# A change to a kernel

A Trainium2 kernel in raw Bass. Each change is traced through the code before it is run; then its result is given, and at the end why.

## The inputs

From the reference program:

~~~python
kernel_name = 'mk_flamingo_gated_d1_seqx_r8_e6acc1'
~~~

The reference program's inputs, by name, type and shape:

~~~text
x: float32 [16, 56, 128]
ctx_1024: float32 [16, 1500, 128]
mask_BxS2_bf1: bool [16, 1500]
g_xattn: float32 [1]
g_ffn: float32 [1]
L0_xattn_ln1_s: float32 [128]
L0_xattn_ln1_b: float32 [128]
L0_xattn_lnc_s: float32 [128]
L0_xattn_lnc_b: float32 [128]
L0_xattn_Wq: float32 [128, 1024]
L0_xattn_Wkv: float32 [128, 2048]
L0_xattn_null_kv: float32 [2, 64]
L0_xattn_Wo: float32 [1024, 128]
L0_xattn_lno_s: float32 [128]
L0_xattn_lno_b: float32 [128]
L0_ffn_wr: float32 [128, 8]
L0_ffn_br: float32 [8]
L0_ffn_w1: float32 [8, 128, 512]
L0_ffn_b1: float32 [8, 512]
L0_ffn_w2: float32 [8, 512, 128]
L0_ffn_b2: float32 [8, 128]
~~~

## The kernel

This version passes the check below. Parts that the changes do not touch are left out, as marked.

~~~python
import concourse.bass as bass
from concourse import mybir
from contextlib import ExitStack
def gated_cross_attention_moe_kernel(nc, x, ctx, mask, cols, rows, Wq, Wkv, Wo, wr, w1, b1, w2, b2,
                                     ident_f32, ident_f16, out):
    fp32, fp16 = mybir.dt.float32, mybir.dt.float16
    ALU = mybir.AluOpType
    ACT = mybir.ActivationFunctionType
    AX = mybir.AxisListType.X
    B, NQ, D = x.shape
    NKEY = ctx.shape[1]
    INNER = Wq.shape[1]
    H = 16
    DH = INNER // H
    NP = H // 2
    E, _, F = w1.shape
    FC = F // 128
    NC = 12
    CK = NKEY // NC
    R = H * NQ
    HR = R // 2
    RT = R // 128
# ... lines 23 to 28 stand in the diff
    GT = NT // 2
# ... lines 30 to 35 stand in the diff
    SHIFT = 10 * 0.6931471805599453
    MASKED = 60000.0
    MASK_BIAS = 1.0e37
# ... lines 39 to 41 left out
    r_dram = nc.dram_tensor("r_scratch", (2, R), fp32, kind="Internal").ap()
    es = ExitStack()
    with es:
        def sb(name, shape, dt=fp32):
            return es.enter_context(nc.sbuf_tensor(name, shape, dt))
        def sem(name):
            return es.enter_context(nc.semaphore(name))
        raw = sb("raw", [CK, 2, NC, D])
        zf = sb("zf", [CK, NC, D])
        z_hi = sb("z_hi", [128, 2, NC, D], fp16)
        z_lo = sb("z_lo", [128, 2, NC, D], fp16)
        zh, zl = z_hi[0:CK], z_lo[0:CK]
        zTh = sb("zTh", [D, 2, NC, 128], fp16)
        zTl = sb("zTl", [D, 2, NC, 128], fp16)
        qh = sb("qh", [D, 2, R], fp16)
# ... lines 57 to 62 left out
        mcol = sb("mcol", [CK, B, NC], fp16)
        mb = sb("mb", [CK, 2, NC])
        Af = sb("Af", [D, R])
        Rb = sb("Rb", [D, R])
# ... lines 67 to 73 left out
        st = sb("st", [CK, NC, 6])
        mu = sb("mu", [CK, NC])
        rs = sb("rs", [CK, NC])
        tmp1 = sb("tmp1", [CK, NC])
# ... lines 78 to 85 stand in the diff
        P07 = sb("P07", [128, 2, RT])
        S7 = sb("S7", [128, RT])
        tot7 = sb("tot7", [128, RT])
        R7 = sb("R7", [128, RT])
# ... lines 90 to 93 left out
        rowbias = sb("rowbias", [D, 1])
# ... lines 95 to 141 left out
        S = es.enter_context(nc.psum_tensor("S", [128, 4, 512], fp32))
        A = es.enter_context(nc.psum_tensor("A", [128, 2, 512], fp32))
        X = es.enter_context(nc.psum_tensor("X", [128, 2, 512], fp32))
# ... lines 145 to 157 left out
        s7_in = sem("s7_in")
        null_in = sem("null_in")
# ... lines 160 to 188 left out
        sim_done = sem("sim_done")
        hi_done = sem("hi_done")
        e_done = sem("e_done")
        lo_done = sem("lo_done")
        pv_done = sem("pv_done")
        a_copied = sem("a_copied")
        zth_in = [sem("zth_in_first"), sem("zth_in_second")]
        ztl_in = [sem("ztl_in_first"), sem("ztl_in_second")]
        q_ready = sem("q_ready")
        qhi_done = sem("qhi_done")
        qlo_done = sem("qlo_done")
# ... lines 200 to 206 stand in the diff
        mt_ready = sem("mt_ready")
        slot_done = sem("slot_done")
        stats_done = sem("stats_done")
        zc_done = sem("zc_done")
        mb_done = sem("mb_done")
# ... lines 212 to 217 stand in the diff
        y_done = sem("y_done")
        wsplit = sem("wsplit")
        tanh_done = sem("tanh_done")
# ... lines 221 to 238 left out
        class Chain:
            def __init__(self, s, wait_ge):
                self.sem, self.wait_ge, self.base, self.n = s, wait_ge, 0, 0
            def wait(self):
                self.wait_ge(self.sem, self.base + self.n)
            def link(self, ins):
                ins.then_inc(self.sem, 1)
                self.n += 1
                self.wait()
        def waiter(eng, gate):
            def wait_ge(s, value):
                eng.wait_ge(s, value)
                if not isinstance(value, int):
                    eng.sem_inc(gate, 1)
# ... lines 253 to 256 left out
        EXPERTS_SPLIT = {0: (0, 1), 1: (2, 3), B - 2: (4, 5), B - 1: (6, 7)}
        EXPERTS_LOADED = {0: (2, 3), 1: (4, 5), B - 2: (6, 7)}
        def flags(b):
            return dict(main=b >= 0, prep=b + 1 < B, znext=b + 2 < B, load=b + 3 < B,
# ... lines 261 to 266 stand in the diff
        def iterate(eng, body, last):
            for b in (-1, 0, 1):
                body(b, b % 2, flags(b))
# ... lines 270 to 272 left out
            for b in range(last, B):
# ... lines 274 to 276 left out
        def _(sp):
            sp.dma_start(x_s[:, :, :], x_v).then_inc(ld_x, 16)
            sp.dma_start(Wq_s, Wq).then_inc(ld_wq, 16)
            sp.dma_start(raw[:, 0], ctx_v[0]).then_inc(ld_ctx[0], 16)
            sp.dma_start(Wkv_s[:, 0:INNER], Wkv[:, 0:INNER]).then_inc(ld_wk, 16)
            with nc.allow_non_contiguous_dma("the mask's 12-byte runs"):
                sp.dma_start(mask_s[:, :, :], mask.rearrange("b (p c) -> p b c", c=NC)).then_inc(ld_m, 16)
            sp.dma_start(Wkv_s[:, INNER:2 * INNER], Wkv[:, INNER:2 * INNER]).then_inc(ld_wv, 16)
            sp.dma_start(raw[:, 1], ctx_v[1]).then_inc(ld_ctx[1], 16)
            sp.dma_start(Wo_s[:, :, :], Wo.rearrange("(t p) n -> p t n", p=128)).then_inc(ld_wo, 16)
            sp.dma_start(rows_s[:, :], rows.partition_broadcast(TT)).then_inc(ld_f, 16)
            for dst, src in ((wr_s[:, :], wr), (b1_s[:, :], b1.rearrange("e (f p) -> (e f) p", p=128)),
                             (b2_s[:, :], b2)):
                sp.dma_start(dst, src).then_inc(ld_f, 16)
            def load_expert(e):
                if e >= 2:
                    sp.wait_ge(wsplit, e - 1)
                sp.dma_start(wst[:, e % 2, 0, :], w1[e]).then_inc(ld_we[e % 2], 16)
                sp.dma_start(wst[:, e % 2, 1, :].rearrange("p (f d) -> p f d", d=D),
                             w2[e].rearrange("(f p) d -> p f d", p=128)).then_inc(ld_we[e % 2], 16)
            load_expert(0)
            load_expert(1)
# ... lines 299 to 326 stand in the diff
                    wait_ge(r_out, 16 * b)
                    if f["b_ge2"]:
# ... lines 329 to 334 stand in the diff
                for e in f["wload"]:
                    load_expert(e)
            sp.wait_ge(split1_done, 1)
            turn(0, 0)
            sp.wait_ge(split2_done, 1)
            turn(0, 1)
            move_null(0, 0)
# ... lines 342 to 348 stand in the diff
            sp.wait_ge(r_out, 16 * b)
            sp.wait_ge(an_done, b - 1)
            sp.dma_start(Rb[:, :], r_dram[0:1, :].partition_broadcast(128)).then_inc(rb_in, 16)
            for g in range(NG):
                sp.wait_ge(fin_done, g + 1)
                sp.dma_start(out_v[:, g * GT:(g + 1) * GT, :], xn[:, g * GT:(g + 1) * GT, :]).then_inc(out_done, 16)
            sp.wait_ge(out_done, 16 * NG)
        @block.gpsimd
        def _(pool):
            wait_ge = waiter(pool, pool_gate)
            ch = Chain(pool_step, wait_ge)
            def ln_small(s, m, r, t1, t2, eps, done=None, gain=1.0):
# ... lines 361 to 366 left out
                ch.link(pool.tensor_tensor(t2, s[:, :, 2], s[:, :, 5], ALU.add))
                ch.link(pool.tensor_tensor(t2, t1, t2, ALU.add))
                ch.link(pool.tensor_scalar(t1, t2, gain / D, 0.0, ALU.mult, ALU.add))
                ins = pool.tensor_tensor(r, t1, mhalf[0:m.shape[0], 0:n], ALU.pow)
                ins.then_inc(done, 1) if done else ch.link(ins)
            def wide(v):
                return v.unsqueeze(2).broadcast_to([CK, NC, D])
            def znorm():
                ln_small(st[:, :, :], mu[:, :], rs[:, :], tmp1[:, :], tmp2[:, :], 1e-6)
            def centre(p):
                ins = pool.tensor_tensor(zf[:, :, :], raw[:, p], wide(mu[:, :]), ALU.subtract)
                ins.then_inc(zc_done, 1)
                return ins
# ... lines 380 to 389 stand in the diff
                    wait_ge(hi_done, n + 1)
                else:
                    ch.link(ins)
                pool.tensor_tensor(lo, z, hi, ALU.subtract).then_inc(done, 1)
            def normalise(u):
                ch.link(pool.tensor_tensor(An[:, :, :], Af[:, :].rearrange("d (h n) -> d h n", n=NQ),
# ... lines 396 to 401 stand in the diff
                ch.link(pool.tensor_scalar(w, w, W_SCALE, 0.0, ALU.mult, ALU.add))
# ... lines 403 to 409 stand in the diff
            for e in range(E):
                pool.memset(erow[:, e:e + 1], float(e - E))
            ch.link(pool.memset(rowmask[:, :], 1.0 / W_SCALE))
            ch.link(pool.memset(rowmask[0:1, :], 0.0))
            ch.link(pool.memset(rowbias[:, :], 0.0))
            ch.link(pool.memset(rowbias[0:1, :], -1.0))
# ... lines 416 to 422 left out
            pool.tensor_tensor(rs[:, :], tmp1[:, :], mhalf[0:CK, 0:NC], ALU.pow).then_inc(c0_rs, 1)
            def halves(i, cs):
                pool.wait_ge(xt_copied, i + 1)
                ch.link(pool.tensor_scalar(xTh[:, cs], xT[:, cs], 1.0, 0.0, ALU.mult, ALU.add))
                pool.tensor_tensor(xTl[:, cs], xT[:, cs], xTh[:, cs], ALU.subtract).then_inc(xhl_done, 1)
            halves(0, slice(0, GTOK))
# ... lines 429 to 455 stand in the diff
                if f["tail"]:
                    wait_ge(rb_in, 16 * b)
# ... lines 458 to 468 stand in the diff
            PER = 1 + LN_STEPS + 1 + 2 + 2
            body(-1, 1, flags(-1))
# ... lines 471 to 476 stand in the diff
            with pool.Fori(2, B - 3, 2) as i:
                ch.base, ch.n = PER * i - 2 * PER + n0, 0
                body(i, 0, STEADY[0])
                assert ch.n == PER
                body(i + 1, 1, STEADY[1])
                assert ch.n == 2 * PER
            ch.base, ch.n = 0, n0 + (B - 4) * PER
# ... lines 484 to 489 stand in the diff
            pool.wait_ge(x8_small, 4)
            ts = slice(GT, NT)
            y, x1, xn1 = y_s[:, ts, :], x_s[:, ts, :], xn[:, ts, :]
# ... lines 493 to 497 left out
            ch.link(pool.tensor_tensor(y, y, tiles(mu8[:, 0:GT]), ALU.subtract))
            ch.link(pool.tensor_tensor(y, y, tiles(rs8[:, 0:GT]), ALU.mult))
            ch.link(pool.tensor_tensor(y, y, features(lno_s), ALU.mult))
            ch.link(pool.tensor_tensor(y, y, features(lno_b), ALU.add))
            ch.link(pool.tensor_tensor(y, y, tiles(gates[:, 0:1].broadcast_to([TT, GT])), ALU.mult))
            pool.tensor_tensor(x1, x1, y, ALU.add).then_inc(x1_done, 1)
# ... lines 504 to 506 left out
            pool.tensor_tensor(xn1, xn1, tiles(rs8[:, 0:GT]), ALU.mult).then_inc(xt_in, 1)
            halves(3, slice(GTOK, NTOK))
        @block.scalar
        def _(act):
            act.dma_start(cols_s[:, :], cols).then_inc(ld_cols, 16)
            act.dma_start(idf[:, :], ident_f32).then_inc(ld_idf, 16)
            act.dma_start(idh[:, :], ident_f16).then_inc(ld_idh, 16)
            for s in range(6):
                dst = (WqT, WkT, WvT)[s // 2]
                act.wait_ge(wt_ready, s + 1)
                act.activation(dst[:, 4 * (s % 2):4 * (s % 2) + 4, :].rearrange("p t d -> p (t d)"),
                               X[:, s % 2, :], ACT.Copy,
                               scale=ATT_SCALE * W_SCALE if s < 2 else 1.0).then_inc(wt_copied, 1)
            def xt_copy(i, scale, bias):
                act.wait_ge(xt_ready, i + 1)
                act.activation(xT[:, (i % 2) * GTOK:(i % 2 + 1) * GTOK], (A[:, i] if i < 2 else X[:, 1])[:, 0:GTOK],
                               ACT.Identity, scale=scale, bias=bias).then_inc(xt_copied, 1)
# ... lines 524 to 526 left out
            for s in range(4):
                h0 = 8 * (s // 2) + s % 2
                act.wait_ge(g_ready, s + 1)
                act.activation(Gh[:, h0:h0 + 7:2, :], S[:, s, :].rearrange("p (t d) -> p t d", d=D),
                               ACT.Copy).then_inc(ghi_done, 1)
            def scores_of(c):
                return S[0:CK, 2 * (c % 2):2 * (c % 2) + 2, 0:HR]
            def exps(b, c, p):
                s = scores_of(c)
                act.wait_ge(sim_done, NC * b + c + 1)
                if not (isinstance(b, int) and NC * b + c < PB):
                    act.wait_ge(pv_done, NC * b + c + 1 - PB)
                if c == 0:
                    act.wait_ge(mb_done, b + 1)
                act.activation(s, s, ACT.Exp, bias=mb[:, p, c:c + 1]).then_inc(e_done, 1)
            def exps_hi(b, c):
                act.wait_ge(e_done, NC * b + c + 1)
                act.activation(Ph[:, c % PB, :].rearrange("p (a r) -> p a r", a=2), scores_of(c),
                               ACT.Copy).then_inc(hi_done, 1)
            def value_copy(k):
                h0 = 8 * (k // 2) + k % 2
                act.wait_ge(m_ready, k + 1)
                act.activation(M[:, h0:h0 + 7:2, :], A[:, k % 2, :].rearrange("p (t d) -> p t d", d=D),
                               ACT.Copy, scale=W_SCALE).then_inc(m_copied, 1)
            def queries(n, p, j):
                query_hi(n, p, j, X[:, j, 0:HR])
                if j == 0:
                    act.wait_ge(null_in, 16 * n)
                null_scores(j, X[0:1, j, 0:HR])
            def query_hi(n, p, j, bank):
                act.wait_ge(q_ready, 2 * n + j + 1)
# ... lines 558 to 565 stand in the diff
                    exp_slot = (f["main"] and c + 2 < NC) or (f["prep"] and c + 2 >= NC)
                    shifts_early = c == 9 and f["prep"] and f["main"]
                    queries_early = c >= 10 and f["znext"] and f["main"] and (f["y"] or c == 11)
                    if c == 11 and not f["main"]:
                        queries(b + 2, p, 1)
                    if exp_slot:
                        exps(*ahead(b, c), p if c + 2 < NC else np_)
                    if shifts_early:
                        shifts(nb, np_)
# ... lines 575 to 578 left out
                    if c == 9 and not f["main"]:
                        shifts(nb, np_)
                    if c == 10 and not f["main"]:
                        act.wait_ge(nv_ready, 1)
                        act.activation(NVb[:, :], A[0:TT, 0, 0:D], ACT.Copy).then_inc(m_copied, 1)
                        act.wait_ge(b1_ready, 1)
                        act.activation(b1T[:, :], A[:, 1, 0:E * FC], ACT.Copy).then_inc(b1_copied, 1)
                    if c == 10 and f["znext"] and not queries_early:
# ... lines 587 to 592 stand in the diff
                act.wait_ge(mt_ready, nb + 1)
                act.activation(qh[0:1, np_, :].rearrange("o (r t) -> o r t", t=RT),
                               X[0:1, :, :].rearrange("o a r -> o (a r)")[:, 0:R]
                               .rearrange("o (t r) -> o r t", t=RT), ACT.Copy).then_inc(slot_done, 1)
# ... lines 597 to 602 stand in the diff
            for j in range(2):
                null_scores(j, S[0:1, 2 + j, 0:HR])
            for k in range(1, 4):
# ... lines 606 to 611 left out
            with act.Fori(2, B - 3, 2) as i:
                body(i, 0, STEADY[0])
                body(i + 1, 1, STEADY[1])
            body(B - 2, 0, flags(B - 2))
            body(B - 1, 1, flags(B - 1))
            def hidden(g):
# ... lines 618 to 620 left out
                act.activation(s, s, ACT.Gelu, scale=1.0 / W_SCALE,
                               bias=b1T[:, FC * (n % E) + f:FC * (n % E) + f + 1]).then_inc(gf_done, 1)
# ... lines 623 to 625 left out
                act.activation(gh[:, n % 2, f, :], s, ACT.Copy).then_inc(gh_done, 1)
            def one_hot_copy(g):
                act.wait_ge(ohT_ready, g + 1)
                act.activation(onehT[:, g * GT:(g + 1) * GT, :].rearrange("e t n -> e (t n)"), X[0:E, 1, 0:GTOK],
                               ACT.Copy).then_inc(ohT_copied, 1)
            def bias2_copy(g):
# ... lines 632 to 634 left out
                act.activation(b2s[:, :, :].rearrange("p t d -> p (t d)"), X[0:TT, 1, :],
                               ACT.Copy).then_inc(b2_copied, 1)
# ... lines 637 to 649 left out
        def _(dve):
# ... lines 651 to 672 left out
            def mask_columns():
# ... lines 674 to 677 left out
                dve.tensor_scalar(mcol[:, :, :], maskf[:, :, :], 1.0 - MASKED, MASKED, ALU.mult,
                                  ALU.add).then_inc(mask_ready, 1)
            def g_low(s):
                h0 = 8 * (s // 2) + s % 2
                dve.wait_ge(ghi_done, s + 1)
                dve.tensor_tensor(Gl[:, h0:h0 + 7:2, :], S[:, s, :].rearrange("p (t d) -> p t d", d=D),
                                  Gh[:, h0:h0 + 7:2, :], ALU.subtract).then_inc(glo_done, 1)
            def halves():
                dve.wait_ge(xt_copied, 3)
                ch.link(dve.tensor_copy(xTh[:, 0:GTOK], xT[:, 0:GTOK]))
                dve.tensor_tensor(xTl[:, 0:GTOK], xT[:, 0:GTOK], xTh[:, 0:GTOK], ALU.subtract).then_inc(xhl_done, 1)
# ... lines 689 to 698 left out
            ch.link(dve.tensor_tensor(tmp2[:, :], tmp1[:, :], tmp2[:, :], ALU.add))
            dve.tensor_scalar(tmp1[:, :], tmp2[:, :], 1.0 / D, None, ALU.mult).then_inc(c0_var, 1)
            ch.link(dve.tensor_tensor(mu[:, :], st[:, :, 1], st[:, :, 4], ALU.add))
            ch.link(dve.tensor_scalar(mu[:, :], mu[:, :], 0.5, None, ALU.mult))
            apply_norm(0, xn[:, :, :], x_s[:, :, :], NT, xt_in)
            dve.wait_ge(wt_copied, 4)
            dve.tensor_scalar(WkT[:, :, 0], WkT[:, :, 0], -1.0, nk_c, ALU.mult, ALU.add).then_inc(fold_k, 1)
            dve.tensor_tensor(zf[:, :, :], raw[:, 0], wide12(mu[:, :]), ALU.subtract).then_inc(zc_done, 1)
            mask_columns()
            dve.wait_ge(wt_copied, 6)
            dve.tensor_scalar(WvT[:, :, 0], WvT[:, :, 0], nv_c, None, ALU.subtract).then_inc(fold_v, 1)
            dve.wait_ge(zc_done, 1)
            dve.wait_ge(c0_rs, 1)
# ... lines 712 to 720 stand in the diff
            for i in range(2, 4):
                g_low(i)
            dve.wait_ge(ld_ctx[1], 16)
            stats(st, raw[:, 1], NC, stats_done)
            def residual(step):
                ts = slice(0, GT)
                y = y_s[:, ts, :]
                if step == 0:
                    dve.wait_ge(x8_small, 2)
                    ch.link(dve.tensor_tensor(y, y, wide8(mu8[:, 0:GT], GT), ALU.subtract))
                if step == 1:
                    ch.link(dve.tensor_tensor(y, y, wide8(rs8[:, 0:GT], GT), ALU.mult))
# ... lines 733 to 741 left out
            def tokens():
# ... lines 743 to 745 left out
                dve.tensor_tensor(xn[:, ts, :], xn[:, ts, :], wide8(rs8[:, 0:GT], GT), ALU.mult).then_inc(xt_in, 1)
            def route(g):
# ... lines 748 to 751 left out
                dve.tensor_tensor(scg, X[0:TT, 1, 0:GT * E].rearrange("p (t e) -> p t e", e=E),
                                  br_r.unsqueeze(1).broadcast_to([TT, GT, E]), ALU.add).then_inc(sc_copied, 1)
                dve.wait_ge(sc_copied, g + 1)
                ch.link(dve.reduce_max(scm[:, ts], scg, AX))
                ch.link(dve.tensor_tensor(eq, scg, scm[:, ts].unsqueeze(2).broadcast_to([TT, GT, E]), ALU.is_equal))
                ch.link(dve.tensor_tensor(eq, eq, erow_w, ALU.mult))
                ch.link(dve.tensor_reduce(esel[:, ts], eq, AX, ALU.min))
                ch.link(dve.tensor_tensor(oh, erow_w, esel[:, ts].unsqueeze(2).broadcast_to([TT, GT, E]), ALU.is_equal))
                dve.tensor_scalar(onehs[:, ts, :], oh, 1.0 / W_SCALE, None, ALU.mult).then_inc(oneh_done, 1)
            def sub(b, c):
                k = c % PB
                dve.wait_ge(hi_done, NC * b + c + 1)
# ... lines 764 to 773 stand in the diff
                dst = y_s[:, :, :].rearrange("p t d -> p (t d)")
                lo_ = (b - 2) * (D // 2)
                v = dst[:, lo_:lo_ + D] if isinstance(b, int) else dst[:, bass.ds(lo_, D)]
                dve.scalar_tensor_tensor(v, X[0:TT, bank, 0:D], 1.0 / W_SCALE, NVb[:, :], ALU.mult,
                                         ALU.add).then_inc(y_done, 2)
            def queries(n, p, j, banks=X):
                dve.wait_ge(null_done, 2 * n + j + 1)
                dve.scalar_tensor_tensor(ql[:, p, j * HR:(j + 1) * HR], banks[:, j, 0:HR], rowmask[:, 0:1],
                                         qh[:, p, j * HR:(j + 1) * HR], ALU.mult,
                                         ALU.subtract).then_inc(qlo_done, 1)
            def a_copy(b, b_ge1):
                dve.wait_ge(pv_done, NC * b + NC)
                if b_ge1:
                    dve.wait_ge(an_done, b)
                dve.tensor_copy(Af[:, :].rearrange("d (a r) -> d a r", a=2), A[:, :, 0:HR]).then_inc(a_copied, 1)
            def context_stats(n, p, ks, ld_value):
                if ks[0] == 0:
                    dve.wait_ge(zc_done, n)
                    dve.wait_ge(ld_ctx[p], ld_value)
                for k in ks:
# ... lines 794 to 823 stand in the diff
                    if c == 9 and f["load"]:
                        context_stats(b + 3, 1 - p, range(HC), 16 * ((b - p) // 2 + 2 + p) if isinstance(b, int)
                                      else (b - p) * 8 + 32 + 16 * p)
                    if (f["main"] and c + 2 < NC) or (f["prep"] and c + 2 >= NC):
# ... lines 828 to 837 stand in the diff
                            stats(st8, y_s[:, 0:GT, :], GT, x8_stats)
                        if 2 <= c <= 4:
                            residual(2 * (c - 2))
                            residual(2 * (c - 2) + 1)
                        if c == 7:
                            tokens()
                        if c == 9:
# ... lines 845 to 866 stand in the diff
            def gather(n, t):
                k, e = GT * n + t, n % E
                tile = (n // E) * GT + t
                dve.wait_ge(ye_ready, k + 1)
                if e == 0:
                    dve.tensor_scalar(moe[:, tile, :], YB[k % 3], onehs[:, tile, e:e + 1], None,
                                      ALU.mult).then_inc(ye_done, 1)
                else:
                    dve.wait_ge(ye_done, k - GT + 1)
                    dve.scalar_tensor_tensor(moe[:, tile, :], YB[k % 3], onehs[:, tile, e:e + 1], moe[:, tile, :],
                                             ALU.mult, ALU.add).then_inc(ye_done, 1)
            def low(g):
                n, f = divmod(g, FC)
                dve.wait_ge(gh_done, g + 1)
                dve.tensor_tensor(gl[n % 2][:, f, :], S[:, g % 4, 0:GTOK], gh[:, n % 2, f, :],
                                  ALU.subtract).then_inc(gl_done, 1)
            def finish(g):
                ts = slice(g * GT, (g + 1) * GT)
                dve.wait_ge(ye_done, GT * E * (g + 1))
                dve.wait_ge(b2_copied, g + 1)
                dve.tensor_tensor(moe[:, ts, :], moe[:, ts, :], b2s[:, :, :], ALU.add).then_inc(moe_fin, 1)
                dve.wait_ge(moe_fin, g + 1)
                dve.scalar_tensor_tensor(xn[:, ts, :], moe[:, ts, :], gates[:, 1:2], x_s[:, ts, :], ALU.mult,
                                         ALU.add).then_inc(fin_done, 1)
            for g in range(NG * E * FC):
                if g == 2:
                    a_copy(B - 1, True)
                low(g)
# ... lines 895 to 901 stand in the diff
                    stats(st8, y_s[:, GT:NT, :], GT, x8_stats)
                if g == X1_DVE:
# ... lines 904 to 913 left out
        def _(pe):
            mm = pe.matmul
# ... lines 916 to 952 left out
            def value_step(k):
                if k < 16:
                    s, i = divmod(k, 4)
                    if i == 0:
                        pe.wait_ge(*((xt_copied, s + 1) if s < 2 else (m_copied, s - 1)))
                    ins = head_product(s, i, WvT, Wo_s, A[:, s % 2, :])
                    if i == 3:
                        ins.then_inc(m_ready, 1)
                elif k < 16 + NP:
                    t = k - 16
                    if t == 0:
                        pe.wait_ge(m_copied, 3)
                    ins = mm(A[0:TT, 0, 0:D], nvrep[:, :], Wo_s[:, t, :], start=(t == 0), stop=(t == NP - 1))
                    if t == NP - 1:
                        ins.then_inc(nv_ready, 1)
                else:
                    pe.wait_ge(ld_f, 16 * 4)
                    pe.wait_ge(m_copied, 4)
                    pe.transpose(A[:, 1, 0:E * FC], b1_s[:, :], idf[0:E * FC, 0:E * FC]).then_inc(b1_ready, 1)
            def sim(b, c, p):
                if c == 0:
                    pe.wait_ge(slot_done, b + 1)
                    pe.wait_ge(qlo_done, 2 * b + 2)
                    for half in range(2):
                        pe.wait_ge(zth_in[half], 16 * b + 16)
                        pe.wait_ge(ztl_in[half], 16 * b + 16)
                if not (isinstance(b, int) and NC * b + c < 2):
                    pe.wait_ge(lo_done, NC * b + c - 1)
                for n, (z, q) in enumerate(((zTh, qh), (zTh, ql), (zTl, qh))):
                    for a in range(2):
                        ins = mm(S[:, 2 * (c % 2) + a, 0:HR], z[:, p, c, :], q[:, p, a * HR:(a + 1) * HR],
                                 start=(n == 0), stop=(n == 2))
                ins.then_inc(sim_done, 1)
            def pv(b, c, p, b_ge1, half):
                if c == 0 and half == 0:
                    if b_ge1:
                        pe.wait_ge(a_copied, b)
# ... lines 990 to 1003 left out
                if half == 1:
                    ins.then_inc(pv_done, 1)
            def queries(n, p, j, n_ge1, banks=X):
                if n_ge1 and j == 0:
                    pe.wait_ge(slot_done, n)
                xh, xl = (v[:, n * NQ:(n + 1) * NQ] if isinstance(n, int) else v[:, bass.ds(n * NQ, NQ)]
                          for v in (xTh, xTl))
                for i in range(H // 2):
                    h = j * (H // 2) + i
                    o = banks[:, j, i * NQ:(i + 1) * NQ]
                    mm(o, Gh[:, h, :], xh, start=True, stop=False)
                    mm(o, Gh[:, h, :], xl, start=False, stop=False)
                    ins = mm(o, Gl[:, h, :], xh, start=False, stop=True)
# ... lines 1017 to 1042 stand in the diff
                if c == 8 and part == 2:
                    pe.wait_ge(mneg_done, nb + 1)
                    for t in range(RT):
                        ins = mm(X[0:1, t // 4, (t % 4) * 128:(t % 4 + 1) * 128], mneg[:, t:t + 1], idh[:, :],
                                 start=True, stop=True)
                    ins.then_inc(mt_ready, 1)
                    if not f["main"]:
                        for k in range(16, 17 + NP):
                            value_step(k)
                if c == 10 and part >= 1 and f["znext"]:
                    queries(b + 2, p, part - 1, True)
            def project(b, bank):
                pe.wait_ge(an_done, b)
# ... lines 1056 to 1062 left out
            def body(b, p, f):
                for c in range(NC):
# ... lines 1065 to 1087 left out
                    if c == NC - 1 and f["y"]:
                        if f["znext"]:
                            pe.wait_ge(qlo_done, 2 * b + 5)
# ... lines 1091 to 1111 left out
            def up(g):
                n, f = divmod(g, FC)
                e = n % E
                if g < 4:
                    pe.wait_ge(lo_done, NC * B - 1 + g // 2)
# ... lines 1117 to 1127 left out
            def down(n, t):
                k, e, p = GT * n + t, n % E, n % 2
                if k == 0:
                    pe.wait_ge(a_copied, B)
# ... lines 1132 to 1147 left out
            pe.wait_ge(split1_done, 1)
# ... lines 1149 to 1158 left out
            for k in range(NG * E * GT):
# ... lines 1160 to 1167 left out
                if k == XT_PE:
                    pe.wait_ge(y_done, B)
# ... lines 1170 to 1204 left out
~~~

## The check

Each version is built for the chip and then run in the instruction-level simulator with its race detector on. The run must end, and the outputs must be finite and agree with the reference within bounds. A version can fail by a data race, a semaphore race, a deadlock, NaN or inf, wrong values, a read of memory that it has not written, or a refusal by the build. The simulator fills memory that was never written with NaN and refuses most reads of bytes that still belong to an earlier tile.

## Change 1, to the kernel above

~~~diff
--- before.py
+++ after.py
@@ -23,6 +23,7 @@
     KC = NC // 3
     KB = KC * CK
     NMX = 3 * RT
+    NPR = (NMX + 1) // 2
     TT = 2 * NQ
     NT = B // 2
     NTOK = B * NQ
@@ -30,6 +31,7 @@
     NG = 2
     GTOK = GT * TT
     HC = NC // 2
+    ZC = 8
     PB = 4
     ATT_SCALE = float(H) ** -0.5
     W_SCALE = 64.0
@@ -78,8 +80,7 @@
         tmp2 = sb("tmp2", [CK, NC])
         mhalf = sb("mhalf", [128, NC])
         nullrow = sb("nullrow", [1, R])
-        null7 = sb("null7", [128, 2, RT])
-        mx4 = sb("mx4", [128, RT, 4])
+        mx4 = sb("mx4", [128, 2, 4, RT])
         shift0 = sb("shift0", [128, 1])
         mneg = sb("mneg", [128, RT], fp16)
         t7 = sb("t7", [128, RT])
@@ -200,7 +201,6 @@
         null_done = sem("null_done")
         mx_ready = sem("mx_ready")
         mx_red = sem("mx_red")
-        ns_done = sem("ns_done")
         mneg_done = sem("mneg_done")
         t7_done = sem("t7_done")
         p0_done = sem("p0_done")
@@ -212,6 +212,7 @@
         split1_done = sem("split1_done")
         split2h_done = sem("split2h_done")
         split2_done = sem("split2_done")
+        tot_done = sem("tot_done")
         r_done = sem("r_done")
         an_done = sem("an_done")
         y_ready = sem("y_ready")
@@ -261,6 +262,11 @@
                         tail=b >= 1, b_ge2=b >= 2, y=b >= 2 and b % 2 == 0, t0y=b >= 3 and b % 2 == 1,
                         prev=b >= 0, wexp=EXPERTS_SPLIT.get(b, ()), wload=EXPERTS_LOADED.get(b, ()),
                         group=b == B - 1)
+        PAIRS = {0: (0,), 1: (1,), 2: (2,), 3: (3, 4), 4: (5,), 5: (6, 7), 6: (8,), 7: (9, 10)}
+        def pair(i):
+            return range(2 * i, min(2 * i + 2, NMX))
+        def pair_banks(b, i):
+            return S[:, 0:2] if isinstance(b, int) and b < 0 and i % 2 else X
         STEADY = [flags(4), flags(5)]
         for f_ in STEADY:
             f_["load"] = True
@@ -299,28 +305,25 @@
             wait_ge = waiter(sp, sp_gate)
             def move_null(n, p):
                 wait_ge(null_done, 2 * n + 2)
-                sp.dma_start(null7[:, p, :], nullrow[0:1, :].rearrange("o (r t) -> o r t", t=RT)).then_inc(null_in, 16)
+                sp.dma_start(mx4[:, p, 3, :], nullrow[0:1, :].rearrange("o (r t) -> o r t", t=RT)).then_inc(null_in, 16)
             def turn(p, half):
-                cs = slice(half * HC, (half + 1) * HC)
+                cs = slice(0, ZC) if half == 0 else slice(ZC, NC)
                 for z, zT, landed in ((z_hi, zTh, zth_in), (z_lo, zTl, ztl_in)):
                     sp.dma_start_transpose(zT[:, p, cs, :],
                                            z[:, p, cs, :].rearrange("p c d -> p (c d)")).then_inc(landed[half], 16)
             def body(b, p, f):
-                if f["prep"] and f["main"]:
-                    wait_ge(sim_done, NC * b)
-                    wait_ge(split1_done, b + 2)
-                    turn(1 - p, 0)
-                    wait_ge(split2_done, b + 2)
-                    turn(1 - p, 1)
+                if f["tail"]:
+                    wait_ge(a_copied, b)
+                    if f["b_ge2"]:
+                        wait_ge(tot_done, b - 1)
+                    sp.dma_start(S7[:, :], Af[0:1, :].rearrange("o (r t) -> o r t", t=RT)).then_inc(s7_in, 16)
                 if f["load"]:
                     wait_ge(zc_done, b + 2)
                     wait_ge(stats_done, b + 2)
                     sp.dma_start(raw[:, 1 - p], ctx_v[b + 3]).then_inc(ld_ctx[1 - p], 16)
-                if f["tail"]:
-                    wait_ge(a_copied, b)
-                    if f["b_ge2"]:
-                        wait_ge(r_done, b - 1)
-                    sp.dma_start(S7[:, :], Af[0:1, :].rearrange("o (r t) -> o r t", t=RT)).then_inc(s7_in, 16)
+                if f["prep"] and f["main"]:
+                    wait_ge(split2_done, b + 2)
+                    turn(1 - p, 1)
                 if f["tail"]:
                     wait_ge(r_done, b)
                     sp.dma_start(r_dram[0, :].rearrange("(r t) -> r t", t=RT), R7[:, :]).then_inc(r_out, 16)
@@ -329,6 +332,10 @@
                         wait_ge(an_done, b - 1)
                     sp.dma_start(Rb[:, :], r_dram[0:1, :].partition_broadcast(128)).then_inc(rb_in, 16)
                 if f["znext"]:
+                    if f["main"]:
+                        wait_ge(sim_done, NC * b + NC)
+                    wait_ge(split1_done, b + 3)
+                    turn(p, 0)
                     if f["main"]:
                         wait_ge(t7_done, b + 1)
                     move_null(b + 2, p)
@@ -342,7 +349,7 @@
             iterate(sp, body, B - 4)
             b = B
             sp.wait_ge(a_copied, b)
-            sp.wait_ge(r_done, b - 1)
+            sp.wait_ge(tot_done, b - 1)
             sp.dma_start(S7[:, :], Af[0:1, :].rearrange("o (r t) -> o r t", t=RT)).then_inc(s7_in, 16)
             sp.wait_ge(r_done, b)
             sp.dma_start(r_dram[0, :].rearrange("(r t) -> r t", t=RT), R7[:, :]).then_inc(r_out, 16)
@@ -380,10 +387,11 @@
             def scale():
                 ch.link(pool.tensor_tensor(zf[:, :, :], zf[:, :, :], wide(rs[:, :]), ALU.mult))
             def split(n, p, c0, done, hi_done=None):
-                cols = mcol[:, n, c0:c0 + HC] if isinstance(n, int) else \
-                    mcol[:, :, :].rearrange("p b c -> p (b c)")[:, bass.ds(n * NC + c0, HC)]
-                ch.link(pool.tensor_copy(zh[:, p, c0:c0 + HC, 0], cols))
-                hi, lo, z = zh[:, p, c0:c0 + HC, 1:D], zl[:, p, c0:c0 + HC, 1:D], zf[:, c0:c0 + HC, 1:D]
+                c1 = NC if c0 else ZC
+                cols = mcol[:, n, c0:c1] if isinstance(n, int) else \
+                    mcol[:, :, :].rearrange("p b c -> p (b c)")[:, bass.ds(n * NC + c0, c1 - c0)]
+                ch.link(pool.tensor_copy(zh[:, p, c0:c1, 0], cols))
+                hi, lo, z = zh[:, p, c0:c1, 1:D], zl[:, p, c0:c1, 1:D], zf[:, c0:c1, 1:D]
                 ins = pool.tensor_scalar(hi, z, 1.0, 0.0, ALU.mult, ALU.add)
                 if hi_done:
                     ins.then_inc(hi_done, 1)
@@ -396,6 +404,17 @@
                                            Rb[:, :].rearrange("d (h n) -> d h n", n=NQ), ALU.mult))
                 ch.link(pool.tensor_scalar(Anh[:, :, u, :], An[:, :, :], 1.0, 0.0, ALU.mult, ALU.add))
                 pool.tensor_tensor(Anl[:, :, u, :], An[:, :, :], Anh[:, :, u, :], ALU.subtract).then_inc(an_done, 1)
+            def total(n, p):
+                wait_ge(s7_in, 16 * (n + 1))
+                wait_ge(p0_done, n + 1)
+                if not (isinstance(n, int) and n < 1):
+                    wait_ge(r_done, n)
+                pool.tensor_tensor(tot7[:, :], S7[:, :], P07[:, p, :], ALU.add).then_inc(tot_done, 1)
+            def null_exponent(n, p):
+                wait_ge(mneg_done, n + 1)
+                if not (isinstance(n, int) and n < 1):
+                    wait_ge(p0_done, n)
+                pool.tensor_tensor(t7[:, :], mneg[:, :], mx4[:, p, 3, :], ALU.add).then_inc(t7_done, 1)
             def split_expert(e):
                 w = wst[:, e % 2]
                 pool.wait_ge(ld_we[e % 2], 32 * (e // 2 + 1))
@@ -403,7 +422,7 @@
                 ch.link(pool.tensor_scalar(wh[:, e], w, 1.0, 0.0, ALU.mult, ALU.add))
                 pool.tensor_tensor(wl[:, e], w, wh[:, e], ALU.subtract).then_inc(wsplit, 1)
             ch.link(pool.memset(mhalf[:, :], -0.5))
-            ch.link(pool.memset(shift0[:, :], SHIFT - 1.0))
+            ch.link(pool.memset(shift0[:, :], SHIFT))
             ch.link(pool.memset(z_hi[96:128], 0.0))
             ch.link(pool.memset(z_lo[96:128], 0.0))
             pool.memset(zl[:, :, :, 0:1], 0.0)
@@ -429,27 +448,27 @@
             halves(1, slice(GTOK, NTOK))
             pool.wait_ge(mask_ready, 1)
             pool.wait_ge(z0_done, 1)
-            split(0, 0, HC, split2_done, split2h_done)
+            split(0, 0, ZC, split2_done, split2h_done)
             pool.tensor_copy(mb[:, 0, :], mbias[:, 0, :]).then_inc(mb_done, 1)
             def body(b, p, f):
                 if f["prep"] and f["main"]:
                     if f["tail"]:
                         wait_ge(pv_done, NC * b)
                         wait_ge(e_done, NC * b)
-                    split(b + 1, 1 - p, HC, split2_done, split2h_done)
+                    split(b + 1, 1 - p, ZC, split2_done, split2h_done)
                     rows = mbias[:, b + 1, :] if isinstance(b, int) else \
                         mbias[:, :, :].rearrange("p b c -> p (b c)")[:, bass.ds((b + 1) * NC, NC)]
                     pool.tensor_copy(mb[:, 1 - p, :], rows).then_inc(mb_done, 1)
                 if f["znext"]:
                     wait_ge(stats_done, b + 3)
                     znorm()
+                if f["tail"]:
+                    total(b - 1, 1 - p)
+                if f["znext"]:
                     wait_ge(split2_done, b + 2)
                     centre(p)
                     wait_ge(zc_done, b + 3)
                     scale()
-                    if f["main"]:
-                        wait_ge(pv_done, NC * b + HC)
-                    split(b + 2, p, 0, split1_done)
                 if f["group"]:
                     ln_tiles(1, 1e-6, GT)
                     ln_tiles(2, 1e-5, GT)
@@ -458,11 +477,12 @@
                     if f["b_ge2"] and p == 1:
                         wait_ge(y_ready, b - 1)
                     normalise(1 - p)
-                if f["prep"]:
-                    wait_ge(mneg_done, b + 2)
-                    if f["prev"]:
-                        wait_ge(p0_done, b + 1)
-                    pool.tensor_tensor(t7[:, :], mneg[:, :], null7[:, 1 - p, :], ALU.subtract).then_inc(t7_done, 1)
+                if f["prep"] and f["main"]:
+                    null_exponent(b + 1, 1 - p)
+                if f["znext"]:
+                    if f["main"]:
+                        wait_ge(pv_done, NC * b + ZC)
+                    split(b + 2, p, 0, split1_done)
                 for e in f["wexp"]:
                     split_expert(e)
             LN_STEPS = 9
@@ -471,6 +491,7 @@
             pool.wait_ge(m_copied, 4)
             ch.link(pool.tensor_scalar(Mh[:, :, :], M[:, :, :], 1.0, 0.0, ALU.mult, ALU.add))
             pool.tensor_tensor(Ml[:, :, :], M[:, :, :], Mh[:, :, :], ALU.subtract).then_inc(m_split, 1)
+            null_exponent(0, 0)
             for b in (0, 1):
                 body(b, b % 2, flags(b))
             n0 = ch.n
@@ -484,6 +505,7 @@
             for b in (B - 2, B - 1):
                 body(b, b % 2, flags(b))
             b = B
+            total(b - 1, 1)
             wait_ge(rb_in, 16 * b)
             normalise(1)
             ln_tiles(3, 1e-6, GT)
@@ -558,8 +580,8 @@
                 act.activation(qh[:, p, j * HR:(j + 1) * HR], bank, ACT.Identity,
                                scale=rowmask[:, 0:1], bias=rowbias[:, 0:1]).then_inc(qhi_done, 1)
             def null_scores(j, row):
-                act.activation(nullrow[0:1, j * HR:(j + 1) * HR], row, ACT.Copy,
-                               scale=-1.0 / W_SCALE).then_inc(null_done, 1)
+                act.activation(nullrow[0:1, j * HR:(j + 1) * HR], row, ACT.Identity,
+                               scale=1.0 / W_SCALE, bias=rowbias[0:1, 0:1]).then_inc(null_done, 1)
             def body(b, p, f):
                 nb, np_ = b + 1, 1 - p
                 for c in range(NC):
@@ -587,6 +609,8 @@
                         queries(b + 2, p, 0)
                     if c == 2 and f["main"]:
                         null_weight(b, p)
+                    if c == NC - 1 and f["main"] and f["prep"]:
+                        a_copy(b, f["tail"])
                     if f["group"] and c == 9:
                         xt_copy(2, 1.0, 0.0)
             def shifts(nb, np_):
@@ -597,6 +621,12 @@
             def null_weight(b, p):
                 act.wait_ge(t7_done, b + 1)
                 act.activation(P07[:, p, :], t7[:, :], ACT.Exp, bias=shift0[:, 0:1]).then_inc(p0_done, 1)
+            def a_copy(b, b_ge1):
+                act.wait_ge(pv_done, NC * b + NC)
+                if b_ge1:
+                    act.wait_ge(an_done, b)
+                act.activation(Af[:, :].rearrange("d (a r) -> d a r", a=2), A[:, :, 0:HR],
+                               ACT.Copy).then_inc(a_copied, 1)
             value_copy(0)
             for j in range(2):
                 query_hi(0, 0, j, S[:, 2 + j, 0:HR])
@@ -712,9 +742,9 @@
             dve.tensor_tensor(zf[:, :, :], zf[:, :, :], wide12(rs[:, :]), ALU.mult).then_inc(z0_done, 1)
             dve.wait_ge(z0_done, 1)
             dve.wait_ge(mask_ready, 1)
-            ch.link(dve.tensor_copy(zh[:, 0, 0:HC, 0], mcol[:, 0, 0:HC]))
-            ch.link(dve.tensor_copy(zh[:, 0, 0:HC, 1:D], zf[:, 0:HC, 1:D]))
-            dve.tensor_tensor(zl[:, 0, 0:HC, 1:D], zf[:, 0:HC, 1:D], zh[:, 0, 0:HC, 1:D],
+            ch.link(dve.tensor_copy(zh[:, 0, 0:ZC, 0], mcol[:, 0, 0:ZC]))
+            ch.link(dve.tensor_copy(zh[:, 0, 0:ZC, 1:D], zf[:, 0:ZC, 1:D]))
+            dve.tensor_tensor(zl[:, 0, 0:ZC, 1:D], zf[:, 0:ZC, 1:D], zh[:, 0, 0:ZC, 1:D],
                               ALU.subtract).then_inc(split1_done, 1)
             for i in range(2):
                 g_low(i)
@@ -764,10 +794,8 @@
                 dve.tensor_tensor(Pl[:, k, :].rearrange("p (a r) -> p a r", a=2),
                                   S[0:CK, 2 * (c % 2):2 * (c % 2) + 2, 0:HR],
                                   Ph[:, k, :].rearrange("p (a r) -> p a r", a=2), ALU.subtract).then_inc(lo_done, 1)
-            def reciprocals(b, p):
-                dve.wait_ge(s7_in, 16 * (b + 1))
-                dve.wait_ge(p0_done, b + 1)
-                ch.link(dve.tensor_tensor(tot7[:, :], S7[:, :], P07[:, p, :], ALU.add))
+            def reciprocals(b):
+                dve.wait_ge(tot_done, b + 1)
                 dve.reciprocal(R7[:, :], tot7[:, :]).then_inc(r_done, 1)
             def take_y(b, bank):
                 dve.wait_ge(y_ready, b)
@@ -794,30 +822,24 @@
                     ins = dve.bn_stats(st[:, k, :], raw[:, p, k, :])
                 if ks[-1] == NC - 1:
                     ins.then_inc(stats_done, 1)
-            def reduce(nb, j):
-                blk, t = divmod(j, RT)
-                dve.wait_ge(mx_ready, NMX * nb + j + 1)
-                dve.reduce_max(mx4[:, t, blk:blk + 1], X[:, j % 2, 0:KB], AX).then_inc(mx_red, 1)
+            def reduce(b, nb, np_, i):
+                js = pair(i)
+                dve.wait_ge(mx_ready, NPR * nb + i + 1)
+                dve.reduce_max(mx4[:, np_].rearrange("q k t -> q (k t)")[:, js[0]:js[0] + len(js)],
+                               pair_banks(b, i)[:, 0:len(js), 0:KB], AX).then_inc(mx_red, 1)
             def body(b, p, f):
                 nb, np_ = b + 1, 1 - p
                 for c in range(NC):
-                    j0 = 3 * (c - 1)
-                    maxima = f["prep"] and 1 <= c <= 7
-                    if maxima and c == 3:
+                    if f["prep"]:
+                        for i in PAIRS.get(c, ()):
+                            reduce(b, nb, np_, i)
+                    if c == 8 and f["prep"]:
+                        dve.wait_ge(mx_red, NPR * (nb + 1))
                         dve.wait_ge(null_in, 16 * (nb + 1))
-                        dve.tensor_scalar(mx4[:, :, 3], null7[:, np_, :], -1.0, -1.0, ALU.mult, ALU.add).then_inc(ns_done, 1)
-                    if maxima:
-                        reduce(nb, j0)
-                        reduce(nb, j0 + 1)
-                    if maxima and c == 7:
-                        reduce(nb, j0 + 2)
-                        dve.wait_ge(mx_red, NMX * (nb + 1))
-                        dve.wait_ge(ns_done, nb + 1)
                         if f["prev"]:
                             dve.wait_ge(t7_done, nb)
-                        dve.tensor_reduce(mneg[:, :], mx4[:, :, :], AX, ALU.max, negate=True).then_inc(mneg_done, 1)
-                    if c == NC - 1 and f["main"] and f["prep"]:
-                        a_copy(b, f["tail"])
+                        dve.tensor_reduce(mneg[:, :], mx4[:, np_].rearrange("q k t -> q t k"), AX, ALU.max,
+                                          negate=True).then_inc(mneg_done, 1)
                     late = c == 10 and not f["y"]
                     if c >= 10 and f["znext"] and not late:
                         queries(b + 2, p, c - 10)
@@ -828,10 +850,9 @@
                         sub(*ahead(b, c))
                     if f["znext"] and late:
                         queries(b + 2, p, c - 10)
-                    if maxima and c < 7:
-                        reduce(nb, j0 + 2)
-                    if c == 0 and f["main"] and f["znext"]:
-                        context_stats(b + 2, p, range(HC, NC), None)
+                    if c < 2 and f["main"]:
+                        if f["znext"]:
+                            context_stats(b + 2, p, range(HC + 3 * c, HC + 3 * c + 3), None)
                     if f["group"]:
                         if c == 0:
                             dve.wait_ge(y_done, NT)
@@ -845,22 +866,19 @@
                             halves()
                         if c == 11:
                             route(0)
-                    if c == 5 and f["tail"]:
-                        reciprocals(b - 1, 1 - p)
+                    if c == 4 and f["tail"]:
+                        reciprocals(b - 1)
                     if c == NC - 1 and f["y"]:
                         take_y(b, 0)
             queries(0, 0, 0, S[:, 2:4, :])
             queries(0, 0, 1, S[:, 2:4, :])
             for b in (-1, 0, 1):
                 body(b, b % 2, flags(b))
-            n0, PER = ch.n, 1
+            n0 = ch.n
             with dve.Fori(2, B - 5, 2) as i:
-                ch.base, ch.n = PER * i - 2 * PER + n0, 0
                 body(i, 0, STEADY[0])
-                assert ch.n == PER
                 body(i + 1, 1, STEADY[1])
-                assert ch.n == 2 * PER
-            ch.base, ch.n = 0, n0 + (B - 6) * PER
+                assert ch.n == n0
             for b in range(B - 4, B):
                 body(b, b % 2, flags(b))
             YB = [A[0:TT, 0, 0:D], A[0:TT, 1, 0:D], X[0:TT, 0, 0:D]]
@@ -895,7 +913,7 @@
                 if g >= FC:
                     gather((g - FC) // GT, g % GT)
                 if g == 4:
-                    reciprocals(B - 1, 1)
+                    reciprocals(B - 1)
                 if g == Y_DVE:
                     take_y(B, 1)
                     dve.wait_ge(y_done, B)
@@ -1017,26 +1035,29 @@
                 ins.then_inc(q_ready, 1)
             def aux(b, p, c, part, f):
                 nb, np_ = b + 1, 1 - p
-                if 1 <= c <= 7:
-                    j = 3 * (c - 1) + part
-                    blk, t = divmod(j, RT)
-                    if j < 2:
-                        if j == 0:
-                            pe.wait_ge(zth_in[0], 16 * nb + 16)
-                            if f["t0y"]:
-                                pe.wait_ge(y_done, b - 1)
+                if part % 2 == 0 and part // 2 < len(PAIRS.get(c, ())):
+                    i = PAIRS[c][part // 2]
+                    if i == 0:
+                        pe.wait_ge(zth_in[0], 16 * nb + 16)
+                        if f["t0y"]:
+                            pe.wait_ge(y_done, b - 1)
                         if f["main"]:
-                            pe.wait_ge(qlo_done, 2 * nb + 1 + j)
+                            pe.wait_ge(qlo_done, 2 * nb + 2)
                         else:
                             pe.wait_ge(qhi_done, 2)
-                    else:
-                        pe.wait_ge(mx_red, NMX * nb + j - 1)
-                    if j == RT:
+                    elif f["main"]:
+                        pe.wait_ge(mx_red, NPR * nb + i)
+                    elif i > 1:
+                        pe.wait_ge(mx_red, i - 1)
+                    if i == RT:
                         pe.wait_ge(zth_in[1], 16 * nb + 16)
-                    mm(X[:, j % 2, 0:KB].rearrange("p (c k) -> p c k", k=CK), qh[:, np_, t:R:RT],
-                       zTh[:, np_, blk * KC:(blk + 1) * KC, 0:CK], start=True, stop=True).then_inc(mx_ready, 1)
-                    if not f["main"] and j % 2:
-                        value_step(4 + j // 2)
+                    for j in pair(i):
+                        blk, t = divmod(j, RT)
+                        ins = mm(pair_banks(b, i)[:, j % 2, 0:KB].rearrange("p (c k) -> p c k", k=CK),
+                                 qh[:, np_, t:R:RT], zTh[:, np_, blk * KC:(blk + 1) * KC, 0:CK], start=True, stop=True)
+                    ins.then_inc(mx_ready, 1)
+                    if not f["main"] and i < NPR - 1:
+                        value_step(4 + i)
                 if c == 8 and not f["main"] and part == 1:
                     value_step(14)
                     value_step(15)
~~~

### Trace

1. Hunks in order.
 - `NPR`, `ZC = 8`. `null7` goes; `mx4` becomes `[128, 2, 4, RT]`. `ns_done` goes, `tot_done` comes.
 - `PAIRS`, `pair`, `pair_banks` (S banks 0-1 or X).
 - SP: `move_null` targets `mx4[:, p, 3, :]`; `turn` cuts at chunk 8; body order changes; `turn(p, 0)` for n=b+2 moves one body earlier, before `move_null`.
 - Pool: `split` by ZC, `total`, `null_exponent`, reordered body.
 - ACT: `null_scores` with bias, `a_copy`.
 - DVE: ZC, paired `reduce`, `reciprocals` without the add, statistics in threes, no chain counting.
 - PE: paired maxima.

2. Sizes. The old trips c=1..7 with three blocks each give NMX=21, so RT=7, R=896, HR=448, NPR=11. PAIRS lists i=0..10, all 11. Blocks hold KC=4 chunks, so ZC=8 is blocks 0 and 1. j=14 is the first of block 2 and lies in pair 7; `if i == RT` waits `zth_in[1]` exactly there.

3. Null arithmetic. Old: mx4 slot = raw/64 - 1, t7 = mneg + raw/64, bias SHIFT-1. New: slot 3 = raw/64 + rowbias[0] = raw/64 - 1, t7 = mneg + that, bias SHIFT. The sums agree. rowbias is already read by `query_hi` on the same queue.

4. mx4. Pair i writes flat columns 2i, 2i+1, that is k*7+t; column 20 is the last, null is 21..27. The reduction `"q k t -> q t k"` over four entries follows `wait_ge(mx_red, NPR * (nb + 1))` and `null_in`. Slot 3 is refilled for n=b+2 only after `t7_done, b + 1`, which implies both readers of n=b are over.

5. Is a bank overwritten before its maxima are read? Main: pair i waits mx_red 11*nb+i, so all earlier pairs are read. b=-1: pair 2 waits 1, pair 3 waits 2, pair 10 waits 9, with X and S[:,0:2] alternating; pair i-2 is read each time. S banks 0-1 previously held G; `qhi_done, 2` follows query products that use every Gl, hence all `g_low` reads. sim(0,0) reuses S0-1 after `slot_done, 1`, which descends from mneg_done and mx_red 11. The gating of `aux` at c=0 is in left-out lines.

6. value_step: i=0..9 gives k=4..13, then 14 and 15 at c=8, as before.

7. ACT `a_copy(b)` at c=11 waits pv_done 12b+12 and an_done b. Pool reaches `normalise` of b-1 via rb_in, which needs r_done b (DVE c=4), tot_done b, s7_in and p0_done. None depends on ACT's c=11, so no cycle. The last copy remains DVE's at g==2; ACT skips B-1 because prep is false.

8. `total`: S7 reuse waits `tot_done, b - 1`; tot7 reuse waits `r_done, n`. P07[:, p] is rewritten for b after t7_done b+1, whose producer waits mneg_done b+1; DVE issues that after its `tot_done` wait at c=4 of body b-1. Ordered.

9. z buffers. Split 1 of b+2 overwrites chunks 0-7 of parity p after pv_done 12b+8. Split 2 waits pv_done 12b. `turn(p, 0)` waits sim_done 12b+12, so zTh of b is read out. `turn(1-p, 1)` lost `sim_done, NC * b`; split2_done b+2 follows pv_done 12b, which covers it.

10. Does one wait on `zth_in[0]` meet only its own increments? Steady trip, b=4: SP issues n=6 after sim_done 60. PE waited zth_in[0] >= 96 (n=5) at c=0 of body 4, before sim(4,11), so n=5 had landed. Ordered.

11. First trip, b=-1. SP issues `turn(0, 0)` (n=0: zth_in[0] += 16, ztl_in[0] += 16), waits split2_done 1, issues `turn(0, 1)`, then move_null(0,0) after null_done 2. In body(-1), tail is false; load waits zc_done 1 and stats_done 1; `f["main"]` is false, so the sim_done wait is skipped. Then `wait_ge(split1_done, b + 3)` is >= 2 and `turn(1, 0)` adds another 16 to the same two semaphores.

12. Does split1_done 2 imply that n=0's transpose has landed? Pool's body(-1) waits stats_done 2, split2_done 1 and zc_done 2, then splits with no pv wait. stats_done 2 comes from DVE after `g_low(3)` and ld_ctx[1]. null_done 2 comes from ACT after the queries for n=0, whose operands are Gh, Gl, xTh and xTl. No printed wait on that path is on zth_in or ztl_in; the first is PE's at i==0 of body(-1), and Pool's m_copied 4 wait comes after its split.

13. The old order: `turn(1, 0)` stood in SP body(0), behind body(-1)'s move_null(1,1), which waits null_done 4. That needs PE's queries(1) at c=10, after PE had waited zth_in[0] >= 16. The old program thus had an order that the move removes for zth_in[0].

14. Consequence: PE's `pe.wait_ge(zth_in[0], 16 * nb + 16)`, value 16 at nb=0, can be met by increments of n=0 and n=1 mixed. Could queue order close it? Both are SP transposes, but the Trainium skill's DMA page states that completion is not FIFO per issuing engine and that two DMAs in flight on one semaphore let a wait pass early. The kernel's own separate first/second semaphores fit that. The likely timing gap is long (normalisation, centring and scaling), so values would probably be right, yet nothing orders the increments.

15. Remaining places. Pool's chain links per body stay 9+1+2+2+1 = 15, the PER; `total` and `null_exponent` use no link. DVE's steady body has none, so `ch.n == n0` holds. Statistics run 6..8 then 9..11, with stats_done on the last only. `reduce_max` takes one PSUM tensor over two banks and writes SBUF; legal.

16. Weighing: data and arithmetic close. The one open place is the start-up `turn(1, 0)`, sharing zth_in[0] and ztl_in[0] with an unwaited `turn(0, 0)`. The forecast is a semaphore race; a detector that treats same-queue DMAs as ordered would let the version pass.

Verdict before the run: it fails with a semaphore race (chance of passing: 35 in 100).

### Result

The version failed with a semaphore race.

~~~text
SemaphoreRace: SP (I-80) increments semaphore 152:zth_in_first from 16 to 32 and is not ordered after PE (I-3178)'s wait for it >= 16, which can be met by SP (I-69) (incremented it to 16) and also by this update: on hardware the wait may pass after either.
~~~

## Trying a fix

Steps 11 to 14 name this fault: I-69 and I-80 are the zth_in[0] increments of turn(0, 0) and body(-1)'s turn(1, 0), unordered around PE's wait for 16.

~~~diff
--- before.py
+++ after.py
@@ -336,4 +336,6 @@
                         wait_ge(sim_done, NC * b + NC)
                     wait_ge(split1_done, b + 3)
+                    wait_ge(zth_in[0], 16 * b + 32)
+                    wait_ge(ztl_in[0], 16 * b + 32)
                     turn(p, 0)
                     if f["main"]:
~~~

Before n=b+2 is transposed, SP waits until both first-half semaphores hold all 16 * (b + 2) increments, so every new increment follows those that PE's waits count. Those transposes were issued one body earlier, or at start-up, so no cycle appears. The second half keeps its old order behind move_null. The risks are a hidden fault elsewhere in this large change and two more register-valued waits on sp_gate. Chance of passing: 80 in 100.

The patched version passed the check.

The run confirms that ordering each first-half transpose behind the previous context's landed increments clears the reported race, and the check then reports no other fault; it was not run on a chip. The patch cures the fault and keeps the early `turn(p, 0)`. It gives up overlap between the first two contexts' first-half transposes, at start-up. The `ztl_in[0]` wait was not tested alone.

## Why change 1 failed

The deciding rule is that an increment which a wait did not count must be ordered after that wait or after the increments that it counted. Before the change, body(0) issued the second context's first half behind `move_null(1, 1)`, whose wait for null_done 4 followed PE's wait. The Trainium skill's DMA page says that two DMAs in flight on one semaphore can let a wait pass early, with data still stale, so on a chip PE could read a transpose that has not fully landed.

The trace in hindsight. The forecast of a semaphore race was right, and steps 11 to 14 decided it. The result settles what step 16 left open: the detector does not take these two DMAs' increments of one semaphore as ordered by their queue. Step 5 rested partly on left-out lines for the `aux` gating at c=0.

To carry over. When a DMA is moved earlier so that two transfers can be in flight on one semaphore, check that each later increment follows the consumer's wait for the earlier value, or the increments which that wait counts. Check it in the start-up trip, where guards are skipped, and for every semaphore that the helper increments.
